# Three-layer graph transformer with edge attention over 100000 nodes

A Trainium2 kernel in raw Bass, and a series of changes to it. Each change is traced through the code, then its result is given.

Each of three layers runs a dense phase over blocks of 1024 nodes, an edge phase over 25 units of edges, and a fix phase that rewrites the nodes that receive edges. The five engines run their own queues, and `barrier` joins them on `phase_end` after every phase. Within a phase a body is issued once per step, and `at(k)` names the unit that lies k steps ahead, so one unit's stages spread over several bodies. Most buffers hold two slots chosen by the unit's parity; `Count` and `Slots` turn semaphores into `done` and `before` waits that guard their reuse. Preparation loads and folds the weights, and the count `prep` reaches 4 when gpsimd, scalar, vector and tensor have each ended their part.

## The inputs

The reference program's inputs, by name, type and shape:

~~~text
x: float32 [100000, 64]
src: int32 [25000]
dst: int32 [25000]
edge_attr_64: float32 [25000, 64]
L0_gnn_WQ: float32 [2, 64, 64]
L0_gnn_WK: float32 [2, 64, 64]
L0_gnn_WE: float32 [2, 64, 64]
L0_gnn_WV: float32 [2, 64, 64]
L0_gnn_WO: float32 [2, 64, 64]
L0_gnn_bO: float32 [2, 64]
L0_gnn_ln1_g: float32 [2, 64]
L0_gnn_ln1_b: float32 [2, 64]
L0_gnn_W1: float32 [2, 64, 128]
L0_gnn_b1: float32 [2, 128]
L0_gnn_W2: float32 [2, 128, 64]
L0_gnn_b2: float32 [2, 64]
L0_gnn_ln2_g: float32 [2, 64]
L0_gnn_ln2_b: float32 [2, 64]
L1_gnn_qk_w: float32 [64, 64]
L1_gnn_qk_b: float32 [64]
L1_gnn_v_w: float32 [64, 64]
L1_gnn_v_b: float32 [64]
L1_gnn_o_w: float32 [64, 64]
L1_gnn_o_b: float32 [64]
L1_gnn_ln_g: float32 [64]
L1_gnn_ln_b: float32 [64]
~~~

## The kernel

This version passes the check below. Parts that the changes do not touch are left out, as marked.

~~~python
import concourse.bass as bass
from concourse import mybir
from contextlib import ExitStack
N, D, E = 100000, 64, 25000
HEADS = (4, 4, 1)
GP = 8
ROWS = 128 * GP
UNITS = -(-N // ROWS)
TAIL = (N - (UNITS - 1) * ROWS) // GP
EP, ET = 125, 200
EUNITS = ET // GP
PW = D + 4
EPS, ZEPS = 1e-5, 1e-6
LN_EXP_SET = 6
FAR = 1 << 20
PHASES = [(kind, layer) for layer in range(3) for kind in ("dense", "edge", "fix")]
RAW = [(k, l) for k, l in PHASES if l != 1 and k != "fix"]
def units(phase):
    return UNITS if phase[0] == "dense" else EUNITS
class Count:
    def __init__(self, sem, phases):
        self.sem, self.base, at = sem, {}, 2
        for ph in PHASES:
            self.base[ph] = at
            at += units(ph) if ph in phases else 0
    def done(self, ph, u):
        return self.sem, self.base[ph] + u.n + 1
    def before(self, ph, u, back=2):
        return self.sem, self.base[ph] + u.n + 1 - back
class Slots:
    def __init__(self, sems, phases):
        self.sems, self.base, at = sems, {}, [0, 0]
        for ph in PHASES:
            self.base[ph] = tuple(at)
            if ph in phases:
                at = [at[h] + 16 * ((units(ph) + 1 - h) // 2) for h in range(2)]
    def done(self, ph, u):
        return self.sems[u.slot], self.base[ph][u.slot] + 16 * (u.turn + 1)
    def before(self, ph, u):
        return self.sems[u.slot], self.base[ph][u.slot] + 16 * u.turn
class Unit:
    def __init__(self, pair, off):
        self.n, self.slot, self.turn = 2 * pair + off, off % 2, pair + off // 2
def periods(eng, count, lo, hi, body):
    def written(u):
        body(lambda k: [Unit(0, u + k)] if 0 <= u + k < count else [])
# ... lines 47 to 58 left out
def build(nc, x, src, dst, edge_attr, WQ, WK, WE, WV, WO, bO, ln1_g, ln1_b, W1, b1, W2, b2, ln2_g, ln2_b,
          qk_w, qk_b, v_w, v_b, o_w, o_b, ln_g, ln_b, out):
    f32, i32 = mybir.dt.float32, mybir.dt.int32
    ALU, ACT, AX = mybir.AluOpType, mybir.ActivationFunctionType, mybir.AxisListType
    ctx = ExitStack()
    with ctx:
        ctx.enter_context(nc.allow_non_contiguous_dma(reason="columns of biases, and single edges"))
        def sb(name, shape, dt=f32):
            return ctx.enter_context(nc.sbuf_tensor(name, shape, dt))
        def pb(name, shape):
            return ctx.enter_context(nc.psum_tensor(name, shape, f32))
        def sem(name):
            return ctx.enter_context(nc.semaphore(name))
        def dram(name, shape):
            return nc.dram_tensor(name, shape, f32)
# ... lines 74 to 86 left out
        WKS, WVS, WQS, WES, WOS = (sb(name, [128, n, 128]) for name, n in
# ... lines 88 to 95 left out
        CENTRED = {"bO0": "cb0", "in1": "cb1", "ob": "cb2", "obf": "cbf", "y0": "zb0", "y1": "zb1"}
        def col(name):
            k = names.setdefault(name, len(names))
            return vec[:, k:k + 1]
# ... lines 100 to 117 left out
        X = sb("X", [128, 2, 2 * GP, D])
        XM = sb("XM", [128, 2, 2 * GP, D])
        SQ0 = sb("SQ0", [128, 2, 2 * GP, D])
        N0 = sb("N0", [128, 2, 2 * GP, D])
        HT = sb("HT", [128, 2, 2, 4, 128])
# ... lines 123 to 125 left out
        NT = sb("NT", [128, 2, 512])
        HID = sb("HID", [128, 2, 512])
        ZT = sb("ZT", [128, 2, 4, 128])
        SQ2 = sb("SQ2", [128, 2, GP, D])
        N2 = sb("N2", [128, 2, GP, D])
        NG = sb("NG", [128, GP, D])
        XS = sb("XS", [128, GP, D])
        gain_row = sb("gain_row", [128, D])
        shift_row = sb("shift_row", [128, D])
        OUT = sb("OUT", [128, 2, GP, D])
        X2 = sb("X2", [128, 2, GP, D])
        EA = sb("EA", [128, 2, GP, D])
        EAT = sb("EAT", [128, 2, 4, 128])
        QS = sb("QS", [128, 512])
        PR = sb("PR", [128, 512])
        PR2 = sb("PR2", [128, 512])
        SC = sb("SC", [128, GP * 4])
        PAY = sb("PAY", [128, 2, PW, GP])
        FL = sb("FL", [128, 2, PW, GP])
        S = sb("S", [128, 2, PW, GP])
        SIN = sb("SIN", [128, 2, PW, GP])
        T = sb("T", [128, 2, PW, GP])
        ZR = sb("ZR", [128, 2, 2, 4, GP])
        ATT = sb("ATT", [128, 2, GP, D])
        ATTT = sb("ATTT", [128, 2, 4, 128])
        CB = sb("CB", [128, 2, GP])
        IN = sb("IN", [128, 2, GP])
        st0 = sb("st0", [128, 2, 5, 2 * GP])
        st2 = sb("st2", [128, 2, 4, GP])
        GB = sb("GB", [128, 2, 2 * GP, D])
        IB = sb("IB", [128, 2, 2 * GP], i32)
# ... lines 157 to 164 left out
        def rows8(ap):
            return ap.rearrange("p (g d) -> p g d", d=D)
        DENSE = [("dense", l) for l in range(3)]
        EDGE = [("edge", l) for l in range(3)]
        FIX = [("fix", l) for l in range(3)]
        UPD = DENSE + FIX
        FFN = [p for p in UPD if p[1] < 2]
        BACK = [p for p in UPD if p[1] > 0]
        P1 = [p for p in UPD if p[1] == 1]
        owner = {"dve": [], "act": [], "pe": [], "pool": []}
        def count(eng, name, phases):
            c = Count(sem(name), phases)
            owner[eng].append(c)
            return c
# ... lines 179 to 228 left out
        mn = count("act", "mn", [EDGE[0], EDGE[2]])
        gon = count("pool", "gon", EDGE)
        fl = count("act", "fl", EDGE)
        pv = count("dve", "pv", EDGE)
        on = count("dve", "on", EDGE)
        sw = count("dve", "sw", EDGE)
        def slots(name, phases):
            return Slots([sem(f"{name}{h}") for h in range(2)], phases)
        ld_x = slots("ld_x", RAW)
        ld_n = slots("ld_n", [p for p in PHASES if p not in RAW])
        ld_r = slots("ld_r", BACK)
        ld_ea = slots("ld_ea", EDGE[:2])
# ... lines 241 to 244 left out
        st_s = slots("st_s", EDGE)
        sc_out = slots("sc_out", FIX)
        gathered = [sem(f"gathered{h}") for h in range(2)]
        ends_out = [sem(f"ends_out{h}") for h in range(2)]
        idx_copied = sem("idx_copied")
        phase_end = sem("phase_end")
        w_loaded, w_ready, ones_set, prep = sem("w_loaded"), sem("w_ready"), sem("ones_set"), sem("prep")
        pool_set, passed = sem("pool_set"), sem("passed")
        w_turned, w_taken = sem("w_turned"), sem("w_taken")
        e_loaded, idx_ready = sem("e_loaded"), sem("idx_ready")
        c_turn, c_scan, c_back, c_ready = sem("c_turn"), sem("c_scan"), sem("c_back"), sem("c_ready")
        def shift1(ph):
            return col("cbf") if ph == ("fix", 2) else col(f"cb{ph[1]}")
        def last(ph):
            return res if ph in BACK else n2
        def leaving(ph):
            return OUT if ph in BACK else N2
        def barrier(eng, ph):
            eng.drain().then_inc(phase_end, 1)
            eng.wait_ge(phase_end, 5 * (PHASES.index(ph) + 1))
        wide = {ph: (2 if ph[0] == "edge" else 1) * GP for ph in PHASES}
        def w(eng, what):
            eng.wait_ge(*what)
        pairs = [("bO", bO), ("g1", ln1_g), ("s1", ln1_b), ("b2", b2), ("g2", ln2_g), ("s2", ln2_b)]
        vectors = [("qkb", qk_b), ("ob", o_b), ("vb", v_b), ("lg", ln_g), ("ls", ln_b)]
        for name in [f"{name}{l}" for name, _ in pairs for l in range(2)] + [name for name, _ in vectors]:
            col(name)
        for l in range(2):
            col(f"fb{l}")
        for l in range(2):
            col(f"y{l}")
            col(f"zb{l}")
        for name in ("in1", "obf", "cb0", "cb1", "cb2", "cbf"):
            col(name)
        N_W = 2 * (len(pairs) + len(vectors)) + 1 + 2 * 6 + 1 + 2 * 3 + 2
        assert names["fb1"] == names["fb0"] + 1
        block = ctx.enter_context(nc.Block())
        @block.sync
        def _(sp):
            sp.wait_ge(ones_set, 1)
            sp.dma_start(src_i[0:EP, :], src.rearrange("(p t) -> p t", t=ET)).then_inc(e_loaded, 16)
            sp.dma_start(dst_i[0:EP, :], dst.rearrange("(p t) -> p t", t=ET)).then_inc(e_loaded, 16)
            grid = dst.rearrange("(p t) -> p t", t=ET)
            sp.dma_start(prev_i[1:EP, :], grid[0:EP - 1, ET - 1:ET]).then_inc(e_loaded, 16)
            sp.dma_start(next_i[0:EP - 1, :], grid[1:EP, 0:1]).then_inc(e_loaded, 16)
            n_w = 0
            def load(to, what):
                nonlocal n_w
                n_w += 1
                sp.dma_start(to, what).then_inc(w_loaded, 16)
            sp.wait_ge(ones_set, 2)
            for q in range(2):
                p = slice(64 * q, 64 * q + 64)
                for name, v in pairs:
                    k = names[f"{name}0"]
                    load(vec[p, k:k + 2], v.rearrange("l p -> p l"))
                for name, v in vectors:
                    load(col(name)[p, :], v.rearrange("(p a) -> p a", a=1))
                for to, m in ((WKS, WK), (WVS, WV), (WQS, WQ), (WES, WE), (WOS, WO)):
                    load(to[p, 0:2, p], m.rearrange("l a b -> a l b"))
                load(W1S[p, :, :], W1.rearrange("l a b -> a l b"))
            load(vec[:, names["fb0"]:names["fb0"] + 2], b1.rearrange("l p -> p l"))
            load(W2S[:, :, :], W2.rearrange("l a b -> a l b"))
            for k, m in enumerate((qk_w, v_w, o_w)):
                for q in range(2):
                    load(wtmp[:, k, 64 * q:64 * q + 64], m)
            load(gain_row[:, :], ln2_g[1:2, :].to_broadcast([128, D]))
            load(shift_row[:, :], ln2_b[1:2, :].to_broadcast([128, D]))
            assert n_w == N_W, (n_w, N_W)
            def node_rows(t, n, parts=slice(0, 128)):
                m = parts.stop - parts.start
                return t[bass.ds(n * ROWS + parts.start * GP, m * GP), :].rearrange("(p g) d -> p g d", g=GP)
            def part(ph, u):
                return slice(0, TAIL if ph[0] == "dense" and isinstance(u.n, int) and u.n == UNITS - 1 else 128)
            early = []
            def started(load_, u):
                return isinstance(u.n, int) and (load_, u.n) in early
            def load_x(ph, u):
                if started(load_x, u):
                    return
                p, h = part(ph, u), u.slot
                w(sp, xm.before(ph, u))
                if ph[0] == "dense":
                    sp.dma_start(X[p, h, 0:GP, :], node_rows(table[ph[1]], u.n, p)).then_inc(ld_x.sems[h], 16)
                else:
                    sp.dma_start(X[:, h, :, :], ends[ph[1]][u.n, :, :, :]).then_inc(ld_x.sems[h], 16)
            def load_n(ph, u):
                if started(load_n, u):
                    return
                p, h = part(ph, u), u.slot
                w(sp, (tpe if ph[0] == "edge" else tp1).before(ph, u))
                if ph[0] == "dense":
                    sp.dma_start(N0[p, h, 0:GP, :], node_rows(normed1, u.n, p)).then_inc(ld_n.sems[h], 16)
# ... lines 338 to 343 left out
            def load_r(ph, u):
                p, h = part(ph, u), u.slot
                w(sp, res.before(ph, u))
                if ph[0] == "dense":
                    sp.dma_start(X2[p, h, :, :], node_rows(x if ph[1] == 1 else x1, u.n, p)).then_inc(ld_r.sems[h], 16)
                else:
                    sp.dma_start(X2[:, h, :, :], ends[0 if ph[1] == 1 else 2][u.n, :, GP:2 * GP, :]).then_inc(ld_r.sems[h], 16)
            def load_ea(ph, u):
                if started(load_ea, u):
                    return
                w(sp, tpe.before(ph, u))
                e3 = edge_attr.rearrange("(p t) d -> p t d", t=ET)
                sp.dma_start(EA[0:EP, u.slot, :, :], e3[:, bass.ds(u.n * GP, GP), :]).then_inc(ld_ea.sems[u.slot], 16)
            def load_s(ph, u):
                if started(load_s, u):
                    return
                w(sp, ts.before(ph, u))
                sp.dma_start(SIN[:, u.slot, :, :], sums[ph[1]][u.n, :, :, :]).then_inc(ld_s.sems[u.slot], 16)
            def store_rows(ph, u):
                p, h = part(ph, u), u.slot
                w(sp, last(ph).done(ph, u))
                sp.dma_start(node_rows(result[ph[1]], u.n, p), leaving(ph)[p, h, :, :]).then_inc(st_out.sems[h], 16)
            def store_sums(ph, u):
                w(sp, sw.done(ph, u))
                sp.dma_start(sums[ph[1]][u.n, :, :, :], S[:, u.slot, :, :]).then_inc(st_s.sems[u.slot], 16)
            def store_targets(ph, u):
                w(sp, n0.done(ph, u))
                sp.dma_start(targets[ph[1]][u.n, :, :, :], N0[:, u.slot, GP:2 * GP, :]).then_inc(st_n.sems[u.slot], 16)
# ... lines 372 to 405 left out
            def stored(slot, ph):
                for h in range(2):
                    w(sp, slot.done(ph, Unit((units(ph) + 1 - h) // 2 - 1, h)))
            def start_early(ph, *loads):
                for load_ in loads:
                    for k in range(2):
                        load_(ph, Unit(0, k))
                        early.append((load_, k))
            def ahead(ph):
                early.clear()
                l = ph[1]
                if ph[0] == "edge":
                    for h in range(2):
                        sp.wait_ge(ends_out[h], 16 * (l + 1) * ((EUNITS + 1 - h) // 2))
                    read = xm if ph in RAW else tp1
                    sp.wait_ge(read.sem, read.base[ph])
# ... lines 422 to 424 left out
                if ph[0] == "fix":
                    if ("edge", l) in st_n_phases:
                        stored(st_n, ("edge", l))
                    for k in (EUNITS - 1, EUNITS):
                        w(sp, st_s.before(("edge", l), Unit(0, k)))
                    start_early(ph, load_s)
                    sp.wait_ge(tpe.sem, tpe.base[ph])
                    start_early(ph, load_n)
            def run(ph):
# ... lines 434 to 439 left out
                else:
                    periods(sp, units(ph), -1, 7, update(ph))
                if k + 1 < len(PHASES):
                    ahead(PHASES[k + 1])
                barrier(sp, ph)
            sp.wait_ge(ones_set, 3)
            start_early(PHASES[0], load_x)
            sp.wait_ge(prep, 4)
            for ph in PHASES:
                run(ph)
        @block.gpsimd
        def _(pool):
            for c in owner["pool"]:
                pool.sem_inc(c.sem, 2)
            pool.memset(ident[:, :], 0.0).then_inc(pool_set, 1)
            pool.wait_ge(pool_set, 1)
            pool.affine_select(out=ident[:, :], in_=ident[:, :], compare_op=ALU.not_equal, fill=1.0,
                               base=0, pattern=[[-1, 128]], channel_multiplier=1).then_inc(pool_set, 1)
            pool.wait_ge(idx_ready, 1)
            pool.drain().then_inc(prep, 1)
            def hold(sem_, value):
                pool.wait_ge(sem_, value)
                pool.sem_inc(passed, 1)
            def gather(l):
                before = l * EUNITS
                def fetch(u, h, k, *unit_before):
                    if l or not (isinstance(k, int) and k == 0):
                        hold(ends_out[h], 16 * (k + l * ((EUNITS + 1 - h) // 2)))
                    pool.tensor_copy(IB[:, h, :], gidx[:, bass.ds(u, 1), :].rearrange("p a k -> p (a k)")).then_inc(idx_copied, 1)
                    hold(idx_copied, idx_base[0] + u + 1)
                    for g in range(2 * GP):
                        if g == GP // 2 and unit_before:
                            put(*unit_before)
                        pool.indirect_dma_start(out=GB[:, h, g, :], out_offset=None, in_=table[l][:, :],
                                                in_offset=bass.IndirectOffsetOnAxis(ap=IB[:, h, g:g + 1], axis=0)
                                                ).then_inc(gathered[h], 16)
                def put(u, h, k):
                    hold(gathered[h], 16 * 2 * GP * (k + 1 + l * ((EUNITS + 1 - h) // 2)))
                    pool.dma_start(ends[l][u, :, :, :], GB[:, h, :, :]).then_inc(ends_out[h], 16)
                fetch(0, 0, 0)
                with pool.Fori(0, EUNITS // 2) as i:
                    fetch(2 * i + 1, 1, i, 2 * i, 0, i)
                    fetch(2 * i + 2, 0, i + 1, 2 * i + 1, 1, i)
                put(EUNITS - 1, 0, EUNITS // 2)
                idx_base[0] += EUNITS
                for h in range(2):
                    pool.wait_ge(ends_out[h], 16 * (l + 1) * ((EUNITS + 1 - h) // 2))
            idx_base = [0]
            def scatter(ph):
                def one(i, h):
                    u = Unit(i, h)
                    hold(*ix.done(ph, u))
                    hold(*last(ph).done(ph, u))
                    for g in range(GP):
                        pool.indirect_dma_start(out=result[ph[1]][:, :],
                                                out_offset=bass.IndirectOffsetOnAxis(ap=IB[:, h, g:g + 1], axis=0),
                                                in_=leaving(ph)[:, h, g, :], in_offset=None,
                                                bounds_check=N - 1, oob_is_err=False).then_inc(sc_out.sems[h], 16)
                with pool.Fori(0, EUNITS // 2) as i:
                    one(i, 0)
                    one(i, 1)
                one(EUNITS // 2, 0)
                for h in range(2):
                    pool.wait_ge(sc_out.sems[h], GP * (sc_out.base[ph][h] + 16 * ((EUNITS + 1 - h) // 2)))
            def flags(ph, u):
                hold(*sw.before(ph, u))
                pool.tensor_copy(CB[:, u.slot, :], cont[:, bass.ds(u.n * GP, GP)])
                pool.tensor_copy(IN[:, u.slot, :], inner[:, bass.ds(u.n * GP, GP)]).then_inc(gon.sem, 1)
            def norm_x(ph, u):
                g, h = 2 * GP, u.slot
                hold(*r0.done(ph, u))
                hold(*tpe.before(ph, u))
                hold(*st_n.before(ph, u))
                pool.tensor_tensor(out=N0[:, h, :, :], in0=XM[:, h, :, :],
                                   in1=st0[:, h, 3, :].unsqueeze(2).to_broadcast([128, g, D]), op=ALU.mult
                                   ).then_inc(n0.sem, 1)
            def centre_x(ph, u):
                h = u.slot
                hold(*ld_x.done(ph, u))
                hold(*mn.done(ph, u))
                hold(*n0.before(ph, u))
                pool.tensor_tensor(out=XM[:, h, :, :], in0=X[:, h, :, :],
                                   in1=st0[:, h, 4, :].unsqueeze(2).to_broadcast([128, 2 * GP, D]), op=ALU.add
                                   ).then_inc(xm.sem, 1)
            def edges(ph):
                def body(at):
                    for u in at(0):
                        flags(ph, u)
                    if ph in RAW:
                        for u in at(3):
                            centre_x(ph, u)
                        for u in at(2):
                            norm_x(ph, u)
                return body
            pool.wait_ge(prep, 4)
            for ph in PHASES:
                if ph[0] == "dense":
                    gather(ph[1])
                if ph[0] == "edge":
                    periods(pool, EUNITS, 0, 3, edges(ph))
                if ph[0] == "fix":
                    scatter(ph)
                barrier(pool, ph)
        @block.scalar
        def _(act):
            act.add_instruction(mybir.InstLoadActFuncSet(name=nc.get_next_instruction_name(), act_func_set_id=LN_EXP_SET, engine=mybir.EngineType.Activation))
            for c in owner["act"]:
                act.sem_inc(c.sem, 2)
            act.drain().then_inc(prep, 1)
            act.wait_ge(prep, 4)
            def square0(ph, u):
                g = wide[ph]
                w(act, xm.done(ph, u))
                act.activation(SQ0[:, u.slot, 0:g, :], XM[:, u.slot, 0:g, :], ACT.Square).then_inc(sq0.sem, 1)
            def rstd(ph, u, st, g, ss, lg, r):
                h = u.slot
                w(act, ss.done(ph, u))
                act.activation(st[:, h, 2, 0:g], st[:, h, 1, 0:g], ACT.Ln, bias=eps_col, scale=1.0 / D).then_inc(lg.sem, 1)
                w(act, lg.done(ph, u))
                act.activation(st[:, h, 3, 0:g], st[:, h, 2, 0:g], ACT.Exp, scale=-0.5).then_inc(r.sem, 1)
            def square1(ph, u):
                w(act, c1.done(ph, u))
                act.activation(SQ1[:, u.slot, :], psC[u.slot], ACT.Square, bias=shift1(ph)).then_inc(sq1.sem, 1)
            def rstd1(ph, u):
                w(act, var1.done(ph, u))
                act.activation(LG1[:, :], psT[u.slot], ACT.Ln, bias=eps_col).then_inc(lg1.sem, 1)
                w(act, lg1.done(ph, u))
                act.activation(R1[:, u.slot, :], LG1[:, :], ACT.Exp, scale=-0.5).then_inc(r1.sem, 1)
            def hidden(ph, u):
                for q in range(2):
                    w(act, h1[q].done(ph, u))
                    ins = act.activation(HID[:, q, :], psH[q], ACT.Relu, bias=col(f"fb{ph[1]}"), scale=1.0)
                ins.then_inc(hid.sem, 1)
            def turned_out(ph, u):
# ... lines 574 to 583 left out
            def square2(ph, u):
                w(act, tz.done(ph, u))
                act.activation(SQ2[:, u.slot, :, :], rows8(psN), ACT.Square).then_inc(sq2.sem, 1)
            def att_turned(ph, u):
                w(act, tpa.done(ph, u))
                act.activation(ATTT[:, u.slot, :, :].rearrange("p j n -> p (j n)"), psC[u.slot], ACT.Copy).then_inc(attT.sem, 1)
# ... lines 590 to 627 left out
            def edges(ph):
                l = ph[1]
                hh = HEADS[l]
                def mean_x(u):
                    w(act, xsum.done(ph, u))
                    act.activation(st0[:, u.slot, 4, :], st0[:, u.slot, 0, :], ACT.Copy, scale=-1.0 / D).then_inc(mn.sem, 1)
                def flags(u):
                    w(act, gon.done(ph, u))
                    w(act, sw.before(ph, u))
                    act.activation(FL[:, u.slot, :, :], IN[:, u.slot, :].unsqueeze(1).to_broadcast([128, PW, GP]),
                                   ACT.Copy).then_inc(fl.sem, 1)
                def queries(u):
                    w(act, mq.done(ph, u))
                    if l < 2:
                        act.activation(QS[:, :], psQ, ACT.Copy).then_inc(qs.sem, 1)
                    else:
                        act.activation(QS[:, :], psQ, ACT.Identity, bias=col("qkb"), scale=1.0).then_inc(qs.sem, 1)
                def weights(u):
                    w(act, cl.done(ph, u))
                    act.activation(PAY[:, u.slot, D:D + hh, :].rearrange("p k g -> p g k"),
                                   SC[:, 0:GP * hh].rearrange("p (g k) -> p g k", k=hh), ACT.Exp).then_inc(ex.sem, 1)
                def ends_turned(u):
                    w(act, tpe.done(ph, u))
                    for k, s_ in ((1, hd), (0, hs)):
                        to = HT[:, u.slot, k, :, :].rearrange("p j n -> p (j n)")
                        if l == 1:
                            act.activation(to, psX[k], ACT.Identity, bias=col("s20"), scale=col("g20")).then_inc(s_.sem, 1)
                        else:
                            act.activation(to, psX[k], ACT.Relu).then_inc(s_.sem, 1)
                    if l < 2:
                        act.activation(EAT[:, u.slot, :, :].rearrange("p j n -> p (j n)"), psX[2], ACT.Copy).then_inc(ea.sem, 1)
                def body(at):
                    for u in at(-1):
                        weights(u)
                    for u in at(0):
                        queries(u)
                    if ph in RAW:
                        for u in at(3):
                            mean_x(u)
                    for u in at(1):
                        ends_turned(u)
                    for u in at(0):
                        flags(u)
                    if ph in RAW:
                        for u in at(2):
                            rstd(ph, u, st0, 2 * GP, ss0, lg0, r0)
                        for u in at(3):
                            square0(ph, u)
                return body
            for ph in PHASES:
                if ph[0] == "edge":
                    periods(act, units(ph), -1, 3, edges(ph))
                else:
# ... lines 681 to 683 left out
        def _(dve):
# ... lines 685 to 687 left out
            def step(ins):
                done[0] += 1
                ins.then_inc(ones_set, 1)
                return done[0]
            def chain(ins):
                step(ins)
                dve.wait_ge(ones_set, done[0])
            for t in (dst_i, src_i):
                dve.memset(t[:, :], FAR if t is dst_i else 0)
            dve.memset(prev_i[:, :], -1)
            dve.memset(next_i[:, :], -1)
            chain(dve.drain())
            for t in (WKS, WVS, WQS, WES, WOS):
                dve.memset(t[:, :, :], 0.0)
            dve.memset(vec[:, :], 0.0)
# ... lines 703 to 735 left out
            dve.memset(inner[:, :].rearrange("p (u g) -> p u g", g=GP)[:, :, 0:1], 0.0)
            for k, n in enumerate((4, 1)):
                for q in range(2):
                    for m in range(n):
                        dve.tensor_reduce(out=heads[k][:, q * n + m:q * n + m + 1],
                                          in_=ident[:, 64 * q + 64 // n * m:64 * q + 64 // n * (m + 1)], axis=AX.X, op=ALU.add)
            chain(dve.drain())
            for k, n in enumerate((4, 1)):
                dve.tensor_scalar(out=heads[k][:, :], in0=heads[k][:, :], scalar1=float(D // n) ** -0.5, scalar2=None, op0=ALU.mult)
            chain(dve.tensor_tensor(out=far_f[:, :], in0=dst_f[:, :], in1=shift_f[:, :], op=ALU.is_equal))
            chain(dve.scalar_tensor_tensor(out=far_f[:, :], in0=far_f[:, :], scalar=float(FAR), in1=dst_f[:, :],
                                           op0=ALU.mult, op1=ALU.add))
            dve.tensor_copy(sidx[:, :], far_f[:, :])
            dve.tensor_copy(gidx[:, :, 0:GP], src_i[:, :].rearrange("p (u g) -> p u g", g=GP))
            chain(dve.tensor_scalar(out=dst_f[:, :], in0=dst_f[:, :], scalar1=float(N - 1), scalar2=None, op0=ALU.min))
            dve.tensor_copy(gidx[:, :, GP:2 * GP], dst_f[:, :].rearrange("p (u g) -> p u g", g=GP))
            dve.drain().then_inc(idx_ready, 1)
            dve.wait_ge(w_loaded, 16 * N_W)
            dve.wait_ge(w_turned, 3)
            for q in range(2):
                p = slice(64 * q, 64 * q + 64)
                dve.tensor_copy(w_v[2][p, p], banks[p, 1, 0:64])
                dve.tensor_copy(w_q[2][p, p], banks[p, 0, 0:64])
                dve.tensor_copy(w_o[2][p, p], banks[p, 2, 0:64])
            dve.drain().then_inc(w_taken, 1)
            for l in range(2):
                dve.tensor_tensor(out=col(f"y{l}"), in0=col(f"s1{l}"), in1=col(f"b2{l}"), op=ALU.add)
                dve.tensor_scalar(out=center_1[l][:, :], in0=center[:, :], scalar1=col(f"g1{l}"), scalar2=None, op0=ALU.mult)
            dve.tensor_scalar(out=center_in[:, :], in0=center[:, :], scalar1=col("g20"), scalar2=None, op0=ALU.mult)
            dve.tensor_tensor(out=col("in1"), in0=col("s20"), in1=col("bO1"), op=ALU.add)
            dve.wait_ge(w_turned, 6)
            for l in range(2):
                dve.tensor_tensor(out=col(f"fb{l}"), in0=col(f"fb{l}"), in1=banks[:, 4 + l, 0:1], op=ALU.add)
            dve.tensor_tensor(out=col("obf"), in0=col("ob"), in1=banks[:, 6, 0:1], op=ALU.add)
            dve.tensor_copy(throughT[:, :], banks[0:PW, 7, 0:128])
            for l in range(2):
                dve.tensor_scalar(out=w_1[l][:, :], in0=w_1[l][:, :], scalar1=col(f"g1{l}"), scalar2=None, op0=ALU.mult)
            dve.drain().then_inc(w_taken, 1)
            dve.wait_ge(w_turned, 7)
            for k, name in enumerate(CENTRED):
                dve.tensor_copy(col(CENTRED[name]), banks[:, 0, k:k + 1])
            for l in range(3):
                for q in range(2):
                    p = slice(64 * q, 64 * q + 64)
                    dve.tensor_reduce(out=wsum[p, l:l + 1], in_=w_o[l][p, p], axis=AX.X, op=ALU.add)
            for l in range(2):
                dve.tensor_reduce(out=wsum[:, 3 + l:4 + l], in_=w_2[l][:, :], axis=AX.X, op=ALU.add)
            chain(dve.drain())
            chain(dve.tensor_scalar(out=wsum[:, 0:5], in0=wsum[:, 0:5], scalar1=1.0 / D, scalar2=None, op0=ALU.mult))
            for l in range(3):
                for q in range(2):
                    p = slice(64 * q, 64 * q + 64)
                    dve.tensor_scalar(out=w_o[l][p, p], in0=w_o[l][p, p], scalar1=wsum[p, l:l + 1], scalar2=None,
                                      op0=ALU.subtract)
            for l in range(2):
                dve.tensor_scalar(out=w_2[l][:, :], in0=w_2[l][:, :], scalar1=wsum[:, 3 + l:4 + l], scalar2=None,
                                  op0=ALU.subtract)
            dve.drain().then_inc(prep, 1)
            dve.wait_ge(prep, 4)
            def sum_x(ph, u):
                g, h = wide[ph], u.slot
                w(dve, ld_x.done(ph, u))
                dve.tensor_reduce(out=st0[:, h, 0, 0:g], in_=X[:, h, 0:g, :], axis=AX.X, op=ALU.add).then_inc(xsum.sem, 1)
            def front_a(ph, u):
                g, h = wide[ph], u.slot
                sum_x(ph, u)
                w(dve, xsum.done(ph, u))
                dve.scalar_tensor_tensor(out=XM[:, h, 0:g, :], in0=st0[:, h, 0, 0:g].unsqueeze(2).to_broadcast([128, g, D]),
                                         scalar=-1.0 / D, in1=X[:, h, 0:g, :], op0=ALU.mult, op1=ALU.add
                                         ).then_inc(xm.sem, 1)
            def squares0(ph, u):
                g, h = wide[ph], u.slot
                w(dve, sq0.done(ph, u))
                dve.tensor_reduce(out=st0[:, h, 1, 0:g], in_=SQ0[:, h, 0:g, :], axis=AX.X, op=ALU.add).then_inc(ss0.sem, 1)
            def norm_x(ph, u):
                g, h = wide[ph], u.slot
                w(dve, r0.done(ph, u))
                w(dve, tp1.before(ph, u))
                dve.scalar_tensor_tensor(out=N0[:, h, 0:g, :], in0=XM[:, h, 0:g, :], scalar=0.0,
                                         in1=st0[:, h, 3, 0:g].unsqueeze(2).to_broadcast([128, g, D]),
                                         op0=ALU.max, op1=ALU.mult).then_inc(n0.sem, 1)
            def h_turned(ph, u):
                w(dve, tp1.done(ph, u))
                to = HT[:, u.slot, 0, :, :].rearrange("p j n -> p (j n)")
                if ph in FIX and ph[1] != 1:
                    ins = dve.tensor_scalar(out=to, in0=psT[u.slot], scalar1=0.0, scalar2=None, op0=ALU.max)
                else:
                    ins = dve.tensor_copy(to, psT[u.slot])
                ins.then_inc(ht.sem, 1)
            def norm1(ph, u):
                h = u.slot
                w(dve, r1.done(ph, u))
                if ph not in FFN:
                    w(dve, zt.before(ph, u))
                dve.scalar_tensor_tensor(out=NT[:, h, :], in0=psC[h], scalar=shift1(ph), in1=R1[:, h, :],
                                         op0=ALU.add, op1=ALU.mult).then_inc(n1.sem, 1)
            def free_out(ph, u):
                if ph[0] == "dense":
                    w(dve, st_out.before(ph, u))
                else:
                    dve.wait_ge(sc_out.sems[u.slot], GP * sc_out.base[ph][u.slot] + 16 * GP * u.turn)
                    dve.tensor_copy(IB[:, u.slot, 0:GP], sidx[:, bass.ds(u.n * GP, GP)]).then_inc(ix.sem, 1)
            def squares2(ph, u):
                w(dve, sq2.done(ph, u))
                dve.tensor_reduce(out=st2[:, u.slot, 1, :], in_=SQ2[:, u.slot, :, :], axis=AX.X, op=ALU.add).then_inc(ss2.sem, 1)
# ... lines 841 to 948 left out
                def clip(u):
                    w(dve, sc.done(ph, u))
                    dve.tensor_scalar(out=SC[:, 0:GP * hh], in0=psS[:, 0:GP * hh], scalar1=5.0, scalar2=-5.0,
                                      op0=ALU.min, op1=ALU.max).then_inc(cl.sem, 1)
# ... lines 953 to 960 left out
                def go_on(u):
                    h = u.slot
                    w(dve, pv.done(ph, u))
                    w(dve, fl.done(ph, u))
                    dve.scalar_tensor_tensor(out=PAY[:, h, 0:D + hh, 0], in0=S[:, 1 - h, 0:D + hh, GP - 1], scalar=CB[:, h, 0:1],
                                             in1=PAY[:, h, 0:D + hh, 0], op0=ALU.mult, op1=ALU.add).then_inc(on.sem, 1)
                def sums_of(u):
                    h = u.slot
                    w(dve, on.done(ph, u))
                    w(dve, st_s.before(ph, u))
                    flat_ = [b[:, h, 0:D + hh, :].rearrange("p c g -> p (c g)") for b in (S, FL, PAY)]
                    dve.tensor_tensor_scan(out=flat_[0], data0=flat_[1], data1=flat_[2], initial=0.0,
                                           op0=ALU.mult, op1=ALU.add).then_inc(sw.sem, 1)
# ... lines 974 to 990 left out
            def carry_over(l):
                hh = HEADS[l]
                dve.wait_ge(c_turn, l + 1)
                dve.tensor_tensor_scan(out=carryT[0:D + hh, 1:129], data0=throughT[0:D + hh, :],
                                       data1=banks[0:D + hh, 0, 0:128], initial=0.0, op0=ALU.mult, op1=ALU.add
                                       ).then_inc(c_scan, 1)
                dve.wait_ge(c_back, l + 1)
                dve.tensor_copy(carry[:, 0:D + hh], banks[:, 1, 0:D + hh]).then_inc(c_ready, 1)
                dve.wait_ge(c_ready, l + 1)
            for ph in PHASES:
# ... lines 1001 to 1006 left out
                barrier(dve, ph)
        @block.tensor
        def _(pe):
            for c in owner["pe"]:
                pe.sem_inc(c.sem, 2)
            pe.wait_ge(w_loaded, 16 * N_W)
            pe.wait_ge(pool_set, 2)
            pe.wait_ge(idx_ready, 1)
            for k in range(3):
                pe.transpose(banks[:, k, 0:64], wtmp[:, k, :], ident[0:64, 0:64]).then_inc(w_turned, 1)
            pe.wait_ge(w_taken, 1)
            for l in range(2):
                ins = pe.matmul(banks[:, 4 + l, 0:1], w_1[l][0:64, :], col(f"s1{l}")[0:64, :], start=True, stop=True)
            ins.then_inc(w_turned, 1)
            for q in range(2):
                p = slice(64 * q, 64 * q + 64)
                ins = pe.matmul(banks[p, 6, 0:1], w_o[2][:, p], col("vb"), start=True, stop=True)
            ins.then_inc(w_turned, 1)
            pe.transpose(banks[0:PW, 7, 0:128], through[:, :], ident[:, :]).then_inc(w_turned, 1)
            pe.wait_ge(w_taken, 2)
            for k, name in enumerate(CENTRED):
                ins = pe.matmul(banks[:, 0, k:k + 1], center[:, :], col(name), start=True, stop=True)
            ins.then_inc(w_turned, 1)
            pe.drain().then_inc(prep, 1)
            pe.wait_ge(prep, 4)
            def turn(to, rows, h, g0=0):
                for j in range(4):
                    ins = pe.transpose(to[:, 128 * j:128 * j + 128],
                                       rows[:, h, g0 + 2 * j:g0 + 2 * j + 2, :].rearrange("p g d -> p (g d)"), ident[:, :])
                return ins
            def flat(buf, h):
                return buf[:, h, :, :].rearrange("p j n -> p (j n)")
            def tp_in(ph, u):
                w(pe, (n0 if ph in RAW else ld_n).done(ph, u))
                if ph == ("dense", 2):
                    w(pe, lg1.before(ph, u))
                turn(psT[u.slot], N0, u.slot).then_inc(tp1.sem, 1)
            def tp_att(ph, u):
                w(pe, att.done(ph, u))
                turn(psC[u.slot], ATT, u.slot).then_inc(tpa.sem, 1)
            def centred(ph, u):
                w(pe, ht.done(ph, u))
                fixed = ph in FIX
                if fixed:
                    w(pe, attT.done(ph, u))
                ins = pe.matmul(psC[u.slot], (center_in if ph[1] == 1 else center)[:, :],
                                HT[:, u.slot, 0, :, :].rearrange("p j n -> p (j n)"), start=True, stop=not fixed)
                if fixed:
                    ins = pe.matmul(psC[u.slot], w_o[ph[1]][:, :], flat(ATTT, u.slot), start=False, stop=True)
                ins.then_inc(c1.sem, 1)
            def variance(ph, u):
                w(pe, sq1.done(ph, u))
                pe.matmul(psT[u.slot], mean[:, :], SQ1[:, u.slot, :], start=True, stop=True).then_inc(var1.sem, 1)
            def hidden(ph, u):
                w(pe, n1.done(ph, u))
                for q in range(2):
                    p = slice(64 * q, 64 * q + 64)
                    pe.matmul(psH[q], w_1[ph[1]][p, :], NT[p, u.slot, :], start=True, stop=True).then_inc(h1[q].sem, 1)
            def net_out(ph, u):
                pe.matmul(psZ, center_1[ph[1]][:, :], NT[:, u.slot, :], start=True, stop=True)
                w(pe, hid.done(ph, u))
                for q in range(2):
                    p = slice(64 * q, 64 * q + 64)
                    ins = pe.matmul(psZ[p, :], w_2[ph[1]][:, :], HID[:, q, :], start=False, stop=True, skip_group_check=True)
                ins.then_inc(c2.sem, 1)
            def to_rows(ph, u):
                w(pe, zt.done(ph, u))
                w(pe, (n2 if ph in FFN else res).before(ph, u, 1))
                for j in range(4):
                    ins = pe.transpose(psN[:, 128 * j:128 * j + 128], ZT[:, u.slot, j, :], ident[:, :])
                ins.then_inc(tz.sem, 1)
            def update(ph):
# ... lines 1079 to 1085 left out
                    for u in at(0):
                        to_rows(ph, u)
                def body(at):
                    for u in at(1):
                        centred(ph, u)
                    if ph in FFN:
                        for u in at(-1):
                            to_rows(ph, u)
                        for u in at(0):
                            hidden(ph, u)
                    else:
                        for u in at(0):
                            to_rows(ph, u)
                    for u in at(1):
                        variance(ph, u)
                    for u in at(2):
# ... lines 1102 to 1108 left out
            def edges(ph):
# ... lines 1110 to 1112 left out
                def turn_ends(u):
                    h = u.slot
                    w(pe, (n0 if ph in RAW else ld_n).done(ph, u))
                    turn(psX[0], N0, h)
                    ins = turn(psX[1], N0, h, GP)
# ... lines 1118 to 1130 left out
                def values(u):
                    w(pe, pv.before(ph, u, 1))
                    for j in range(4):
                        ins = pe.matmul(psV[:, 128 * j:128 * j + 128], HT[:, u.slot, 0, j, :], w_v[l][:, :], start=True, stop=True)
                    ins.then_inc(mv.sem, 1)
# ... lines 1136 to 1151 left out
            for ph in PHASES:
                if ph[0] == "fix":
                    hh = HEADS[ph[1]]
                    pe.transpose(banks[0:D + hh, 0, 0:128], S[:, (EUNITS - 1) % 2, 0:D + hh, GP - 1], ident[:, :]).then_inc(c_turn, 1)
                    pe.wait_ge(c_scan, ph[1] + 1)
                    pe.transpose(banks[:, 1, 0:D + hh], carryT[0:D + hh, 0:128], ident[0:D + hh, 0:D + hh]).then_inc(c_back, 1)
                    pe.wait_ge(c_ready, ph[1] + 1)
                if ph[0] == "edge":
# ... lines 1160 to 1163 left out
_INS = ['x', 'src', 'dst', 'edge_attr_64', 'L0_gnn_WQ', 'L0_gnn_WK', 'L0_gnn_WE', 'L0_gnn_WV', 'L0_gnn_WO', 'L0_gnn_bO',
        'L0_gnn_ln1_g', 'L0_gnn_ln1_b', 'L0_gnn_W1', 'L0_gnn_b1', 'L0_gnn_W2', 'L0_gnn_b2', 'L0_gnn_ln2_g', 'L0_gnn_ln2_b',
        'L1_gnn_qk_w', 'L1_gnn_qk_b', 'L1_gnn_v_w', 'L1_gnn_v_b', 'L1_gnn_o_w', 'L1_gnn_o_b', 'L1_gnn_ln_g', 'L1_gnn_ln_b']
def kernel(**inputs):
# ... lines 1168 to 1173 left out
    for name in _INS:
        a = _np.ascontiguousarray(inputs[name])
        arrays[f"in_{name}_dram"] = a
        args.append(nc.dram_tensor(f"in_{name}_dram", a.shape, _mybir.dt.from_np(a.dtype), kind="ExternalInput").ap())
    args.append(nc.dram_tensor("out_0_dram", (N, D), _mybir.dt.float32, kind="ExternalOutput").ap())
# ... lines 1179 to 1182 left out
~~~

## The check

Each version is built for the chip and then run in the instruction-level simulator with its race detector on. The run must end, and the outputs must be finite and agree with the reference within bounds. A version can fail by a data race (a PSUM bank conflict among them), a semaphore race, a deadlock, NaN or inf, wrong values, a read of memory that it has not written, or a refusal by the build. The simulator fills memory that was never written with NaN and refuses most reads of bytes that still belong to an earlier tile.

## Change 1, to the kernel above

This one passes the check and is taken as given; some later changes start from it.

~~~diff
--- before.py
+++ after.py
@@ -248,7 +248,7 @@
         ends_out = [sem(f"ends_out{h}") for h in range(2)]
         idx_copied = sem("idx_copied")
         phase_end = sem("phase_end")
-        w_loaded, w_ready, ones_set, prep = sem("w_loaded"), sem("w_ready"), sem("ones_set"), sem("prep")
+        w_loaded, m_loaded, ones_set, prep = sem("w_loaded"), sem("m_loaded"), sem("ones_set"), sem("prep")
         pool_set, passed = sem("pool_set"), sem("passed")
         w_turned, w_taken = sem("w_turned"), sem("w_taken")
         e_loaded, idx_ready = sem("e_loaded"), sem("idx_ready")
@@ -276,7 +276,8 @@
             col(f"zb{l}")
         for name in ("in1", "obf", "cb0", "cb1", "cb2", "cbf"):
             col(name)
-        N_W = 2 * (len(pairs) + len(vectors)) + 1 + 2 * 6 + 1 + 2 * 3 + 2
+        N_W = 2 * (len(pairs) + len(vectors)) + 1 + 2 * 3 + 2
+        N_M = 2 * 6 + 1
         assert names["fb1"] == names["fb0"] + 1
         block = ctx.enter_context(nc.Block())
         @block.sync
@@ -287,10 +288,7 @@
             grid = dst.rearrange("(p t) -> p t", t=ET)
             sp.dma_start(prev_i[1:EP, :], grid[0:EP - 1, ET - 1:ET]).then_inc(e_loaded, 16)
             sp.dma_start(next_i[0:EP - 1, :], grid[1:EP, 0:1]).then_inc(e_loaded, 16)
-            n_w = 0
             def load(to, what):
-                nonlocal n_w
-                n_w += 1
                 sp.dma_start(to, what).then_inc(w_loaded, 16)
             sp.wait_ge(ones_set, 2)
             for q in range(2):
@@ -300,17 +298,12 @@
                     load(vec[p, k:k + 2], v.rearrange("l p -> p l"))
                 for name, v in vectors:
                     load(col(name)[p, :], v.rearrange("(p a) -> p a", a=1))
-                for to, m in ((WKS, WK), (WVS, WV), (WQS, WQ), (WES, WE), (WOS, WO)):
-                    load(to[p, 0:2, p], m.rearrange("l a b -> a l b"))
-                load(W1S[p, :, :], W1.rearrange("l a b -> a l b"))
             load(vec[:, names["fb0"]:names["fb0"] + 2], b1.rearrange("l p -> p l"))
-            load(W2S[:, :, :], W2.rearrange("l a b -> a l b"))
             for k, m in enumerate((qk_w, v_w, o_w)):
                 for q in range(2):
                     load(wtmp[:, k, 64 * q:64 * q + 64], m)
             load(gain_row[:, :], ln2_g[1:2, :].to_broadcast([128, D]))
             load(shift_row[:, :], ln2_b[1:2, :].to_broadcast([128, D]))
-            assert n_w == N_W, (n_w, N_W)
             def node_rows(t, n, parts=slice(0, 128)):
                 m = parts.stop - parts.start
                 return t[bass.ds(n * ROWS + parts.start * GP, m * GP), :].rearrange("(p g) d -> p g d", g=GP)
@@ -455,6 +448,13 @@
             pool.wait_ge(pool_set, 1)
             pool.affine_select(out=ident[:, :], in_=ident[:, :], compare_op=ALU.not_equal, fill=1.0,
                                base=0, pattern=[[-1, 128]], channel_multiplier=1).then_inc(pool_set, 1)
+            pool.wait_ge(ones_set, 2)
+            for q in range(2):
+                p = slice(64 * q, 64 * q + 64)
+                for to, m in ((WKS, WK), (WVS, WV), (WQS, WQ), (WES, WE), (WOS, WO)):
+                    pool.dma_start(to[p, 0:2, p], m.rearrange("l a b -> a l b")).then_inc(m_loaded, 16)
+                pool.dma_start(W1S[p, :, :], W1.rearrange("l a b -> a l b")).then_inc(m_loaded, 16)
+            pool.dma_start(W2S[:, :, :], W2.rearrange("l a b -> a l b")).then_inc(m_loaded, 16)
             pool.wait_ge(idx_ready, 1)
             pool.drain().then_inc(prep, 1)
             def hold(sem_, value):
@@ -531,7 +531,6 @@
                         for u in at(2):
                             norm_x(ph, u)
                 return body
-            pool.wait_ge(prep, 4)
             for ph in PHASES:
                 if ph[0] == "dense":
                     gather(ph[1])
@@ -664,13 +663,14 @@
                     if ph in RAW:
                         for u in at(3):
                             mean_x(u)
-                    for u in at(1):
-                        ends_turned(u)
                     for u in at(0):
                         flags(u)
                     if ph in RAW:
                         for u in at(2):
                             rstd(ph, u, st0, 2 * GP, ss0, lg0, r0)
+                    for u in at(1):
+                        ends_turned(u)
+                    if ph in RAW:
                         for u in at(3):
                             square0(ph, u)
                 return body
@@ -751,6 +751,7 @@
             dve.tensor_copy(gidx[:, :, GP:2 * GP], dst_f[:, :].rearrange("p (u g) -> p u g", g=GP))
             dve.drain().then_inc(idx_ready, 1)
             dve.wait_ge(w_loaded, 16 * N_W)
+            dve.wait_ge(m_loaded, 16 * N_M)
             dve.wait_ge(w_turned, 3)
             for q in range(2):
                 p = slice(64 * q, 64 * q + 64)
@@ -771,9 +772,6 @@
             for l in range(2):
                 dve.tensor_scalar(out=w_1[l][:, :], in0=w_1[l][:, :], scalar1=col(f"g1{l}"), scalar2=None, op0=ALU.mult)
             dve.drain().then_inc(w_taken, 1)
-            dve.wait_ge(w_turned, 7)
-            for k, name in enumerate(CENTRED):
-                dve.tensor_copy(col(CENTRED[name]), banks[:, 0, k:k + 1])
             for l in range(3):
                 for q in range(2):
                     p = slice(64 * q, 64 * q + 64)
@@ -790,6 +788,9 @@
             for l in range(2):
                 dve.tensor_scalar(out=w_2[l][:, :], in0=w_2[l][:, :], scalar1=wsum[:, 3 + l:4 + l], scalar2=None,
                                   op0=ALU.subtract)
+            dve.wait_ge(w_turned, 7)
+            for k, name in enumerate(CENTRED):
+                dve.tensor_copy(col(CENTRED[name]), banks[:, 0, k:k + 1])
             dve.drain().then_inc(prep, 1)
             dve.wait_ge(prep, 4)
             def sum_x(ph, u):
@@ -1010,6 +1011,7 @@
             for c in owner["pe"]:
                 pe.sem_inc(c.sem, 2)
             pe.wait_ge(w_loaded, 16 * N_W)
+            pe.wait_ge(m_loaded, 16 * N_M)
             pe.wait_ge(pool_set, 2)
             pe.wait_ge(idx_ready, 1)
             for k in range(3):
@@ -1089,10 +1091,10 @@
                     for u in at(1):
                         centred(ph, u)
                     if ph in FFN:
+                        for u in at(0):
+                            hidden(ph, u)
                         for u in at(-1):
                             to_rows(ph, u)
-                        for u in at(0):
-                            hidden(ph, u)
                     else:
                         for u in at(0):
                             to_rows(ph, u)
~~~

## Change 2, on top of change 1

~~~diff
--- before.py
+++ after.py
@@ -466,7 +466,7 @@
                     if l or not (isinstance(k, int) and k == 0):
                         hold(ends_out[h], 16 * (k + l * ((EUNITS + 1 - h) // 2)))
                     pool.tensor_copy(IB[:, h, :], gidx[:, bass.ds(u, 1), :].rearrange("p a k -> p (a k)")).then_inc(idx_copied, 1)
-                    hold(idx_copied, idx_base[0] + u + 1)
+                    hold(idx_copied, before + u + 1)
                     for g in range(2 * GP):
                         if g == GP // 2 and unit_before:
                             put(*unit_before)
@@ -481,12 +481,10 @@
                     fetch(2 * i + 1, 1, i, 2 * i, 0, i)
                     fetch(2 * i + 2, 0, i + 1, 2 * i + 1, 1, i)
                 put(EUNITS - 1, 0, EUNITS // 2)
-                idx_base[0] += EUNITS
                 for h in range(2):
                     pool.wait_ge(ends_out[h], 16 * (l + 1) * ((EUNITS + 1 - h) // 2))
-            idx_base = [0]
             def scatter(ph):
-                def one(i, h):
+                def scatter_unit(i, h):
                     u = Unit(i, h)
                     hold(*ix.done(ph, u))
                     hold(*last(ph).done(ph, u))
@@ -496,9 +494,9 @@
                                                 in_=leaving(ph)[:, h, g, :], in_offset=None,
                                                 bounds_check=N - 1, oob_is_err=False).then_inc(sc_out.sems[h], 16)
                 with pool.Fori(0, EUNITS // 2) as i:
-                    one(i, 0)
-                    one(i, 1)
-                one(EUNITS // 2, 0)
+                    scatter_unit(i, 0)
+                    scatter_unit(i, 1)
+                scatter_unit(EUNITS // 2, 0)
                 for h in range(2):
                     pool.wait_ge(sc_out.sems[h], GP * (sc_out.base[ph][h] + 16 * ((EUNITS + 1 - h) // 2)))
             def flags(ph, u):
@@ -541,7 +539,8 @@
                 barrier(pool, ph)
         @block.scalar
         def _(act):
-            act.add_instruction(mybir.InstLoadActFuncSet(name=nc.get_next_instruction_name(), act_func_set_id=LN_EXP_SET, engine=mybir.EngineType.Activation))
+            act.add_instruction(mybir.InstLoadActFuncSet(name=nc.get_next_instruction_name(), act_func_set_id=LN_EXP_SET,
+                                                         engine=mybir.EngineType.Activation))
             for c in owner["act"]:
                 act.sem_inc(c.sem, 2)
             act.drain().then_inc(prep, 1)
@@ -1091,10 +1090,10 @@
                     for u in at(1):
                         centred(ph, u)
                     if ph in FFN:
+                        for u in at(-1):
+                            to_rows(ph, u)
                         for u in at(0):
                             hidden(ph, u)
-                        for u in at(-1):
-                            to_rows(ph, u)
                     else:
                         for u in at(0):
                             to_rows(ph, u)
~~~

The change replaces `idx_base[0]` with `before` in `fetch`, renames `one` to `scatter_unit`, wraps a long line, and puts `to_rows` ahead of `hidden` in tensor's `update`. Two things are to be checked: whether `before + u + 1` equals the number of `idx_copied` increments due at each hold in every layer, and whether `to_rows` at -1 can have its waits met before `hidden` at 0 is issued.

Each `fetch` raises `idx_copied` once, and no other printed line raises it. `EUNITS` is 200 // 8 = 25. `gather` calls `fetch(0, 0, 0)` and then 12 trips with units `2 * i + 1` and `2 * i + 2`, so 25 fetches run in the order 0 to 24. The phase loop calls `gather` for layers 0, 1 and 2 in turn. At the hold for unit u of layer l, 25l + u + 1 increments are due, and `before` is `l * EUNITS`: 0, 25 and 50. The rename reaches the definition and all three calls, and the wrapped call keeps its arguments.

Take the tensor body whose `at(0)` is unit 5. `to_rows` of unit 4 waits on `zt` for unit 4 and on `n2.before` with back 1, base + 4, which counts units 0 to 3. `hidden` of unit 5 raises `h1` for unit 5 only; scalar's `hidden` of that unit waits on it, and its `hid` feeds `net_out` of that unit. `hidden` of 4 and `to_rows` of 3 were issued one body earlier, and the kernel above, which passes, has the two steps in this order, so neither wait needs the step behind it.

Verdict: it passes the check.

Result: the version passed the check.

## Change 3, to the kernel above

~~~diff
--- before.py
+++ after.py
@@ -248,7 +248,7 @@
         ends_out = [sem(f"ends_out{h}") for h in range(2)]
         idx_copied = sem("idx_copied")
         phase_end = sem("phase_end")
-        w_loaded, w_ready, ones_set, prep = sem("w_loaded"), sem("w_ready"), sem("ones_set"), sem("prep")
+        w_loaded, m_loaded, ones_set, prep = sem("w_loaded"), sem("m_loaded"), sem("ones_set"), sem("prep")
         pool_set, passed = sem("pool_set"), sem("passed")
         w_turned, w_taken = sem("w_turned"), sem("w_taken")
         e_loaded, idx_ready = sem("e_loaded"), sem("idx_ready")
@@ -517,7 +517,6 @@
                 h = u.slot
                 hold(*ld_x.done(ph, u))
                 hold(*mn.done(ph, u))
-                hold(*n0.before(ph, u))
                 pool.tensor_tensor(out=XM[:, h, :, :], in0=X[:, h, :, :],
                                    in1=st0[:, h, 4, :].unsqueeze(2).to_broadcast([128, 2 * GP, D]), op=ALU.add
                                    ).then_inc(xm.sem, 1)
@@ -526,10 +525,10 @@
                     for u in at(0):
                         flags(ph, u)
                     if ph in RAW:
+                        for u in at(2):
+                            norm_x(ph, u)
                         for u in at(3):
                             centre_x(ph, u)
-                        for u in at(2):
-                            norm_x(ph, u)
                 return body
             pool.wait_ge(prep, 4)
             for ph in PHASES:
~~~

The change removes the hold on `n0` from `centre_x`, issues `norm_x` ahead of `centre_x` in gpsimd's `edges`, and replaces the semaphore name `w_ready` with `m_loaded`. Two things are to be checked: whether the waits of `norm_x` at 2 can be met before `centre_x` at 3 is issued, and whether all reads of an `XM` slot are finished before `centre_x` writes it again.

Take the body whose `at(0)` is unit 0: `norm_x` of 2, then `centre_x` of 3. `r0` of 2 follows `ss0` and `sq0`, and `square0` of 2 waits for `centre_x` of 2, issued one gpsimd body earlier. Ahead of that `rstd` scalar has `mean_x` of 3, whose `load_x` waits for `centre_x` of 1, then `ends_turned` of 1, which needs `norm_x` of 1, and `flags` of 0, which gpsimd issued first. `tpe.before` and `st_n.before` name unit 0, whose `turn_ends` and `store_targets` wait on `n0` of 0. None of these waits names `centre_x` of 3.

`centre_x` of 3 overwrites the slot of unit 1. Its hold on `mn` stands on `mean_x` of 3, queued behind `square0` of 2, which waited on `xm` for unit 2. Gpsimd issued that `centre_x` right after `norm_x` of 1. The Trainium skill's "GPSIMD Engine Reference" says a core finishes its share before the next instruction and completion needs all eight cores, so `norm_x` of 1 has ended. `square0` of 1 ended before the `r0` that `norm_x` of 1 held. The new semaphore name is not used.

Verdict: it passes the check.

Result: the version passed the check.

## Change 4, on top of change 1

~~~diff
--- before.py
+++ after.py
@@ -751,7 +751,6 @@
             dve.tensor_copy(gidx[:, :, GP:2 * GP], dst_f[:, :].rearrange("p (u g) -> p u g", g=GP))
             dve.drain().then_inc(idx_ready, 1)
             dve.wait_ge(w_loaded, 16 * N_W)
-            dve.wait_ge(m_loaded, 16 * N_M)
             dve.wait_ge(w_turned, 3)
             for q in range(2):
                 p = slice(64 * q, 64 * q + 64)
@@ -772,6 +771,9 @@
             for l in range(2):
                 dve.tensor_scalar(out=w_1[l][:, :], in0=w_1[l][:, :], scalar1=col(f"g1{l}"), scalar2=None, op0=ALU.mult)
             dve.drain().then_inc(w_taken, 1)
+            dve.wait_ge(w_turned, 7)
+            for k, name in enumerate(CENTRED):
+                dve.tensor_copy(col(CENTRED[name]), banks[:, 0, k:k + 1])
             for l in range(3):
                 for q in range(2):
                     p = slice(64 * q, 64 * q + 64)
@@ -788,9 +790,6 @@
             for l in range(2):
                 dve.tensor_scalar(out=w_2[l][:, :], in0=w_2[l][:, :], scalar1=wsum[:, 3 + l:4 + l], scalar2=None,
                                   op0=ALU.subtract)
-            dve.wait_ge(w_turned, 7)
-            for k, name in enumerate(CENTRED):
-                dve.tensor_copy(col(CENTRED[name]), banks[:, 0, k:k + 1])
             dve.drain().then_inc(prep, 1)
             dve.wait_ge(prep, 4)
             def sum_x(ph, u):
~~~

The change removes vector's own wait on `m_loaded` and moves its wait for `w_turned` to reach 7, with the copies of the `CENTRED` columns, ahead of the `wsum` reductions. Two things are to be checked: whether vector's waits on `w_turned` order its uses of the loaded matrices after those loads, and whether tensor can raise `w_turned` to 7 without a later vector step.

Tensor keeps `pe.wait_ge(m_loaded, 16 * N_M)`, 16 × 13 = 208, ahead of its first transpose, and each of the three transposes of `wtmp` raises `w_turned` by 1. Vector's `dve.wait_ge(w_turned, 3)` therefore passes only after all 13 matrix loads have landed. After the memsets, every printed vector step on the weights stands behind that line: the copies into `w_v[2]`, `w_q[2]` and `w_o[2]`, the scaling of `w_1`, the `wsum` reductions, and the subtractions on `w_o` and `w_2`. The memsets of those buffers precede `ones_set` at 2, for which gpsimd waits before it loads.

`w_turned` climbs 3 for the transposes, 1 for the `w_1` matmuls, 1 for the `w_o[2]` pair, 1 for `through` and 1 for the last of the six `CENTRED` matmuls, which makes 7. Tensor's waits on the way are `w_loaded`, `m_loaded`, `pool_set`, `idx_ready` and `w_taken` at 1 and 2. Vector issues the second `dve.drain().then_inc(w_taken, 1)` directly above the moved wait, and `idx_ready` long before it. No `wsum` step feeds those matmuls, so tensor reaches 7 while vector waits.

Verdict: it passes the check.

Result: the version passed the check.

## Change 5, to the kernel above

~~~diff
--- before.py
+++ after.py
@@ -517,7 +517,6 @@
                 h = u.slot
                 hold(*ld_x.done(ph, u))
                 hold(*mn.done(ph, u))
-                hold(*n0.before(ph, u))
                 pool.tensor_tensor(out=XM[:, h, :, :], in0=X[:, h, :, :],
                                    in1=st0[:, h, 4, :].unsqueeze(2).to_broadcast([128, 2 * GP, D]), op=ALU.add
                                    ).then_inc(xm.sem, 1)
~~~

The change removes the hold on `n0` from gpsimd's `centre_x`, leaving its holds on `ld_x` and `mn`. Two things are to be checked: whether `square0` has finished reading an `XM` slot before `centre_x` overwrites it for the unit two later, and whether `norm_x` of the earlier unit has finished reading that `XM` slot by the same point.

Units 0 and 2 share slot 0 of `XM`. In gpsimd's body `at(3)` precedes `at(2)`, so its queue runs `centre_x` of 0, `centre_x` of 1, `norm_x` of 0, `centre_x` of 2. `norm_x` of 0 starts with `hold(*r0.done(ph, u))`. `rstd` raises `r0` after `ss0`, and `squares0` raises `ss0` after `sq0`. Gpsimd passes that hold before `centre_x` of 2, so `square0` of 0 has finished its read.

For `norm_x` of 0 only the holds on `ld_x` and `mn` remain. `load_x` of 2 waits on `xm.before`, base + 1: `centre_x` of 0. `mean_x` of 2 is queued behind `square0` of 1, which waits for `centre_x` of 1. Scalar's `ends_turned` of 0, which follows `n0` through `tpe`, stands behind `mean_x` of 2. The waits reach `centre_x` of 1 and stop short of `norm_x` of 0, so its read and the overwrite are unordered. By the Trainium skill's "GPSIMD Engine Reference" each core finishes its share on its own 16 partitions first, so a chip would not be harmed; the race detector's rule is broken.

Verdict: it fails with a data race.

Result: the version failed with a data race.

~~~text
RaceCondition: Single-core race (core 0)
WRITE(XM) without proper synchronization with prior op READ(XM) which is Pool instruction #461, but this WRITE is only synchronized with Pool instructions through #460.
Prior Instruction I-1445 :  PL TensorTensor out=[dt.float32@N0_set:[[2048, 128], [1, 1024]]] in=[dt.float32@XM_set:[[2048, 128], [1, 1024]], dt.float32@st0_set+48:[[160, 128], [1, 16], [0, 64]]] op=AluOpType.mult  update:S[n0]++1
Current Instruction I-1450 :  PL TensorTensor out=[dt.float32@XM_set:[[2048, 128], [1, 1024]]] in=[dt.float32@X_set:[[2048, 128], [1, 1024]], dt.float32@st0_set+64:[[160, 128], [1, 16], [0, 64]]] op=AluOpType.add  update:S[xm]++1
~~~

## Change 6, on top of change 1

~~~diff
--- before.py
+++ after.py
@@ -1011,7 +1011,6 @@
             for c in owner["pe"]:
                 pe.sem_inc(c.sem, 2)
             pe.wait_ge(w_loaded, 16 * N_W)
-            pe.wait_ge(m_loaded, 16 * N_M)
             pe.wait_ge(pool_set, 2)
             pe.wait_ge(idx_ready, 1)
             for k in range(3):
@@ -1091,10 +1090,10 @@
                     for u in at(1):
                         centred(ph, u)
                     if ph in FFN:
+                        for u in at(-1):
+                            to_rows(ph, u)
                         for u in at(0):
                             hidden(ph, u)
-                        for u in at(-1):
-                            to_rows(ph, u)
                     else:
                         for u in at(0):
                             to_rows(ph, u)
~~~

The change removes tensor's own wait on `m_loaded` and puts `to_rows` ahead of `hidden` in the FFN branch of tensor's `update`. Two things are to be checked: whether each tensor read of a matrix loaded under `m_loaded` is ordered after its load by `w_taken` or `prep`, and whether `to_rows` at -1 can have its waits met before `hidden` at 0 is issued.

Ahead of `pe.wait_ge(w_taken, 1)` tensor reads only `wtmp` and `ident`, in three transposes covered by `w_loaded` and `pool_set`. Its first reads of other weights, `w_1[l][0:64, :]` and then `w_o[2][:, p]`, stand behind that wait. Vector raises `w_taken` after `dve.wait_ge(m_loaded, 16 * N_M)`, 16 × 13 = 208, so all 13 gpsimd loads have landed. Reads inside the phases, such as `w_v[l]` and `w_2[ph[1]]`, stand behind `pe.wait_ge(prep, 4)`, which includes vector's increment. Vector's own wait for `w_turned` at 3 needs only the transposes, so no circle forms.

Take the FFN body whose `at(0)` is unit 7. `to_rows` of unit 6 waits on `zt` for unit 6 and on `n2.before` with back 1, base + 6, which counts units 0 to 5. `hidden` of 6 and `to_rows` of 5 were issued one body earlier, so both counts grow from issued work. `hidden` of 7 raises `h1` for unit 7, which scalar's `hidden` of 7 awaits before raising `hid` for `net_out` of 7. That count is of a later unit than either wait names, and the kernel above, which passes, has the two steps in this order.

Verdict: it passes the check.

Result: the version passed the check.
